# A change to a kernel

A Trainium2 kernel in raw Bass. Each change is traced through the code before it is run; then its result is given, and at the end why.

## The inputs

The reference program's inputs, by name, type and shape:

~~~text
L0_attn_x: float32 [4, 1024, 256]
L0_attn_Wq_down: float32 [256, 1024]
L0_attn_Wk_down: float32 [256, 1024]
L0_attn_Wv_down: float32 [256, 1024]
L0_attn_Wq_up_c: float32 [64, 8]
L0_attn_Wq_up_e: float32 [64, 8]
L0_attn_Wk_up_c: float32 [64, 8]
L0_attn_Wk_up_e: float32 [64, 8]
L0_attn_Wv_up: float32 [64, 16]
L0_attn_Wc: float32 [256, 256]
L0_ffn_router_w: float32 [8, 256]
L0_ffn_router_b: float32 [8]
L0_ffn_temperature: float32 [1]
L0_ffn_wg: float32 [8, 256, 512]
L0_ffn_wp: float32 [8, 256, 512]
L0_ffn_wo: float32 [8, 512, 256]
~~~

## The kernel

This version passes the check below. Parts that the changes do not touch are left out, as marked.

~~~python
import numpy as np
import concourse.bass as bass
from concourse import mybir
from contextlib import ExitStack
from collections import defaultdict
B, T, C, H, L, DH = 4, 1024, 256, 16, 64, 16
N = B * T
E, FF = 8, 512
NU = 16
NB = T // 128
REG = N + 128
ZERO = E * REG
TA, TB, NT = 2 * (B - 1) * NB - E + 1, 2 * (B - 1) * NB + E - 1, 2 * B * NB + E - 1
TC = NT - TA
WSZ = 2 * FF * 2 + 4 * C
STEPS = [(q, kb) for q in range(2) for kb in range(4 * q + 4)]
ROWS = (0, 2, 4, 6, 1, 5, 3, 7)
BANKS = (([(7, 0, 512, 0)], 28, 1), ([(7, 512, 1024, 0)], 29, 1), ([(6, 0, 512, 0)], 15, 1),
         ([(4, 512, 640, 0), (6, 512, 896, 128)], 11, 4), ([(5, 0, 512, 0)], 23, 1),
         ([(1, 0, 256, 0), (5, 512, 768, 256)], 18, 4), ([(4, 0, 512, 0)], 8, 1), ([(3, 0, 512, 0)], 24, 1),
         ([(0, 0, 128, 0), (2, 0, 384, 128)], 3, 4))
MAXES = [(p, *bank) for p in range(2) for bank in BANKS]
FIRST = [7, 8, 16, 17, *range(7), *range(9, 16)]
EDGE = [n for n, (q, kb) in enumerate(STEPS) if kb >= 4 * q]
NEVER, LATE, U, AHEAD, PAIR = 1 << 60, 200, 4608, 3000, 0.55
LANDS, PROJECT, MARGIN = 7000, 100, 1000
FILLS = 128
LAST = ["j", "k", "k1", "k2", "l", "l1", "m", "m1", "n", "o", "p", "p1", "q0", "q1"]
TABLES = {B - 2: ["s", "s1", "s2", "s3", "s4"], B - 1: ["t", "t1", "u", "u1", "u2"]}
class Plan:
    def __init__(self):
        self.order, self.at, self.count = [], {}, defaultdict(int)
        self.bank, self.before, self.left, self.held, self.turn = {}, {}, [None] * 3, [False] * 3, 0
        self.score = {}
    def mark(self, sem, *key):
        self.count[sem] += 1
        self.at[key] = self.count[sem]
    def add(self, *item):
        self.order.append(item)
    def job(self, *key):
        while self.held[self.turn % 3]:
            self.turn += 1
        k = self.turn % 3
        self.turn += 1
        self.held[k] = True
        self.bank[key], self.before[key] = k, self.left[k]
        self.mark("pe_x", "x", *key)
    def sjob(self, *key):
        self.score[key] = len(self.score)
    def emptied(self, who, *key):
        k = self.bank[key]
        self.held[k], self.left[k] = False, (who, *key)
        self.mark("act_x" if who == "A" else "dve_x", "f", *key)
class Model:
    def __init__(self):
        self.now = dict(P=0, A=0, D=0, G=0)
        self.end, self.s, self.x, self.open = {}, [], [], False
    def run(self, engine, ready, took, *key):
        self.now[engine] = max(self.now[engine], ready) + took
        done = self.now[engine] + LATE
        if key:
            self.end[key] = done
        return done
    def of(self, *key):
        return self.end.get(key, NEVER)
    def half(self):
        return NEVER if self.open else self.s[-2] if len(self.s) > 1 else 0
    def banks(self, n=1):
        k = len(self.x) + n - 4
        return self.x[k] if k >= 0 else 0
def width(n):
    q, kb = STEPS[n]
    return 512 - max(0, kb * 128 - q * 512)
PACE = [width(n) + 60 for n in range(12)]
PACE = [p * U / sum(PACE) for p in PACE]
BEFORE = [sum(PACE[:n]) for n in range(12)]
def plan():
    p = Plan()
    add, mark, job, emptied, sjob = p.add, p.mark, p.job, p.emptied, p.sjob
    def fold():
        for i in range(3):
            for a in range(2):
                add("fold", i, a)
                job("fold", i, a)
                emptied("A", "fold", i, a)
        for i in range(3):
            add("we", i)
            job("we", i)
            emptied("D", "we", i)
    t = Model()
    t.end["xt", 0] = 0
    def spaced(begin, end, n):
        return [begin + (end - begin) * i / n for i in range(n)]
    def router_weights():
        yield lambda: 0, -30000
        add("rw", 0)
        job("rw0")
        emptied("D", "rw0")
        job("rw1")
        emptied("A", "rw1")
        e = t.run("P", 0, 700)
        t.x.append(t.run("D", e, 200, "rw0"))
        t.x.append(t.run("A", e, 590, "rw1"))
        yield lambda: t.of("rw1"), -20000
        add("rw", 1)
        job("rw2")
        emptied("D", "rw2")
        t.x.append(t.run("D", t.run("P", 0, 500), 600))
    def projections():
        for u in range(NU):
            when = spaced(U * (u - 3) + PROJECT, U * (u - 3) + PROJECT + 800, 4) if u > 2 else spaced(-40000 + 15000 * u, -39000 + 15000 * u, 4)
            for ch in range(2):
                for kt in range(2):
                    yield (lambda: max(t.half(), t.of("xt", u // 4)) if (not u or parts[u - 1] == 2) and at_step(u, 2 + 2 * ch) else NEVER, lambda: 0)[kt], when[2 * ch + kt]
                    add("pj", u, ch, kt)
                    e = t.run("P", (t.half, lambda: 0)[kt](), 860)
                    t.open = not kt
                    if kt == 0:
                        sjob("pj", u, ch)
                        continue
                    a = t.run("A", e, 480)
                    t.s.append(a)
                    ropes.append((u, ch, 2, max(a, t.of("kq", u - 1) if u else 0) if u < 3 else 0))
    def at_step(u, n):
        return u < 3 or stage[0] >= 24 * (u - 3) + n
    def rotary():
        def due():
            if ropes:
                u, ch, phase, ready = ropes[0]
                if at_step(u, 8 + 2 * ch if phase == 2 else 13 + 3 * ch):
                    return ready
            return NEVER
        while True:
            yield due, -50000
            u, ch, phase, ready = ropes.pop(0)
            add("pj", u, ch, phase)
            if phase == 2:
                for part in "ABC":
                    mark("pool_rope", part, u, ch)
                if ch and u % 4 == 1:
                    t.end["xt", u // 4 + 1] = t.now["P"] + 9000
                if u < 3:
                    t.run("D", ready, 720)
                    ropes.insert(0, (u, ch, 3, t.run("G", ready, 3700) + MARGIN * u))
                else:
                    ropes.append((u, ch, 3, 0))
            else:
                mark("act_part", "h", u, ch)
                mark("pool_rope", "D", u, ch)
                parts[u] += 1
                if u < 3:
                    add("kq", u, ch)
                    t.end["kq", u] = t.run("G", t.run("A", ready, 520), 1225) + LANDS
                    if u == ch == 0:
                        t.end["half",] = t.end["kq", u]
    def stores():
        for u in range(3, NU):
            yield lambda: 0 if parts[u] == 2 and at_step(u, 23) else NEVER, -45000
            for ch in range(2):
                add("kq", u, ch)
            t.end["kq", u] = t.of("s", u - 3) + LANDS
    def values():
        for b in range(B):
            when = spaced(U * (4 * b - 2), U * 4 * b - 1500, 8) if b else spaced(-25000, -24000, 8)
            for i in range(4):
                for h in range(2):
                    yield (lambda: max(t.half(), t.of("rw0"), t.of("xt", b), t.of("pv", 48 * (b - 1) - 1) if b > 1 else 0), lambda: 0)[h], when[2 * i + h]
                    add("v", b, i, h)
                    e = t.run("P", 0 if h else t.half(), 880)
                    t.open = not h
                    if h:
                        t.s.append(t.run("A", e, 680, "v", b))
                    else:
                        sjob("v", b, i)
    def maxima():
        for u in range(NU):
            when = spaced(U * (u - 1) - 1500, U * u - 1700, 20) if u else spaced(-10000, -9000, 20)
            for i in range(len(MAXES)):
                n = i if u else FIRST[i]
                yield lambda: max(t.of("kq", u) if u or i > 3 else t.of("half"), t.banks(2) - 250), when[i]
                add("m", u, n)
                segments = MAXES[n][1]
                edges = sum(k1 == (qb + 1) * 128 for qb, _, k1, _ in segments)
                e = t.run("P", max(t.of("kq", u) if u or i > 3 else t.of("half"), t.banks(2) - 250), 50 + 512 * PAIR + 110 * edges)
                for a in range(2):
                    job("m", u, n, a)
                for a in range(2):
                    emptied("D", "m", u, n, a)
                    t.x.append(t.run("D", e, 600))
            add("mm", u)
            t.run("D", 0, 270, "mm", u)
            yield lambda: max(t.of("mm", u), t.banks()), when[19]
            add("mt", u)
            job("mt", u)
            emptied("D", "mt", u)
            d = t.run("D", t.run("P", max(t.of("mm", u), t.banks()), 110), 400)
            t.x.append(d)
            t.end["m", u] = d + 5000
    def rstd(key):
        mark("rs", "rs", *key)
        add("rs0", *key)
        yield 0.6
        add("rs1", *key)
    def batch_end(b):
        for i in range(5):
            if i < 4:
                add("et", b, i)
                if b < B - 1:
                    sjob("et", b, i)
                else:
                    job("et", b, i)
                    emptied("A", "et", b, i)
                yield 0.8
            if i == 0:
                continue
            for n in (2 * i - 2, 2 * i - 1):
                add("ep", b, n)
                job("ep", b, n)
                emptied("D", "ep", b, n)
                yield 1.0
        yield from rstd(("e", b, 8))
        for i in range(8):
            add("en", b, i)
            yield 0.2
        add("el", b)
    def batch_ends():
        for b in range(B - 1):
            when = spaced(U * (4 * b + 4) + 1500, U * (4 * b + 4) + (U * 2 if b < 2 else U * 1.3), 22)
            for i in range(5):
                if i < 4:
                    yield lambda: max(t.of("ot", 4 * b + 3, 1), t.half()), when[3 * i]
                    add("et", b, i)
                    sjob("et", b, i)
                    a = t.run("A", t.run("P", t.half(), 440), 480, "et", b, i)
                    t.s.append(a)
                if i == 0:
                    continue
                for n in (2 * i - 2, 2 * i - 1):
                    yield lambda: max(t.of("et", b, i - 1), t.banks()), when[3 * i - 2 + n % 2]
                    add("ep", b, n)
                    job("ep", b, n)
                    emptied("D", "ep", b, n)
                    t.x.append(t.run("D", t.run("P", t.banks(), 880), 550))
                    t.run("D", 0, 500)
            mark("rs", "rs", "e", b, 8)
            yield lambda: 0 if still() else NEVER, when[13]
            add("rs0", "e", b, 8)
            d = t.run("A", t.run("D", 0, 200), 400) + 800
            yield lambda: d if still() else NEVER, when[13]
            add("rs1", "e", b, 8)
            d = t.run("D", d, 1600)
            gone = later(1)
            yield lambda: d if still() and gone() else NEVER, when[13]
            add("el", b)
            t.run("D", d, 600, "batch", b)
            gone = later(1)
            for i in range(8):
                yield lambda: d if free() and gone() else NEVER, when[14 + i]
                add("en", b, i)
                gone = later(1)
    def route(hf):
        for r in range(3):
            for part in "abcdefghi":
                add("r", hf, r, part)
                if part in "abgi":
                    mark("act_fn", "fn", hf, r, part)
                if part in "ab":
                    mark("dve_fn", "fv", hf, r, part)
                if part in "dfh":
                    job("r", hf, r, part)
                if part in "egi":
                    emptied("D", "r", hf, r, chr(ord(part) - 1))
                yield 1
        for part in LAST + TABLES.get(hf, []):
            add("r", hf, 3, part)
            if part == "j":
                mark("act_fn", "fn", hf, 3, part)
                mark("dve_fn", "fv", hf, 3, part)
            if part == "n":
                job("r", hf, 3, part)
            if part == "o":
                emptied("D", "r", hf, 3, "n")
            if part == TABLES[B - 1][-1]:
                add("rows")
            yield 1
        for i in range(NB * hf, NB * hf + NB):
            add("sc", hf, i)
            yield 1
    def rows():
        for i, when in enumerate(spaced(U, U * 12, FILLS)):
            yield lambda: 0 if stage[0] else NEVER, when
            add("z", i)
    def free():
        return 8 <= stage[0] % 24 < 15 or stage[0] == 24 * NU - 1
    def still():
        return not 7 <= stage[0] % 24 < 16
    def later(n):
        now = stage[0]
        return lambda: stage[0] >= now + n or stage[0] == 24 * NU - 1
    def routes():
        for b in range(B - 1):
            n, start = 27 + len(LAST) + len(TABLES.get(b, [])), U * (4 * b + 4) + (U * 1.7 if b < 2 else 4800)
            parts, gone = route(b), later(0)
            for i, when in enumerate(spaced(start, start + U * (2.4 if b < 2 else 1.5), n + NB)):
                yield lambda: t.of("batch", b) if gone() and (b == 2 or (free() if i >= n else still())) else NEVER, when
                next(parts)
                gone = later(4 if i == n - 1 else 1)
            next(parts, None)
    def scores():
        for u in range(NU):
            yield lambda: max(t.of("kq", u), t.of("m", u)), U * u
            b = u // 4
            if u >= 14:
                add("fw", u)
            for n in range(12):
                w = width(n)
                for pr in range(2):
                    k = 12 * u + n
                    yield lambda: max(t.half(), t.of("v", b), t.of("pv", k - 3) if k > 2 else 0), U * u + BEFORE[n] + pr * PACE[n] / 2
                    add("s", u, n, pr)
                    stage[0] = 24 * u + 2 * n + pr
                    a = t.run("A", t.run("P", t.half(), 20 + w * PAIR, "s", u), 50 + w * 1.667, "e", k)
                    sjob("s", u, n, pr)
                    t.s.append(a)
                    t.end["p", k] = t.run("G", a, 410) if n in EDGE else a
    def products():
        for u in range(NU):
            for n, (q, kb) in enumerate(STEPS):
                k, g = 12 * u + n, 2 * u + q
                yield lambda: max(t.of("p", k) if t.of("e", k) < NEVER and full(u, n) else NEVER,
                                  t.of("oc", g - 1) if kb == 0 and g else 0,
                                  t.of("ot", *divmod(g - 1, 2)) if kb == 4 * q + 3 and g else 0), U * u + BEFORE[n] + 600
                add("pv", u, n)
                e = t.run("P", t.of("p", k), 60 + width(n) * 1.72, "pv", k)
                if kb == 4 * q + 3:
                    add("oc", u, q)
                    t.run("A", e, 590, "oc", g)
    def full(u, n):
        return ("s", u, n, 1) in p.score
    def outputs():
        for u in range(NU):
            for q in range(2):
                yield lambda: max(t.of("oc", 2 * u + q), t.banks()), U * u + 2304 * q + 2500
                add("ot", u, q)
                job("ot", u, q)
                emptied("D", "ot", u, q)
                t.x.append(t.run("D", t.run("P", max(t.of("oc", 2 * u + q), t.banks()), 440), 750, "ot", u, q))
    def run(gen):
        for _ in gen:
            pass
    ropes, parts, stage = [], defaultdict(int), [0]
    fold()
    streams = [[g, None] for g in (scores(), products(), outputs(), rotary(), stores(), projections(), maxima(), values(), batch_ends(),
                                   router_weights(), rows(), routes())]
    for stream in streams:
        stream[1] = next(stream[0])
    while True:
        heads = [(head[0](), head[1], i) for i, (_, head) in enumerate(streams) if head]
        heads = [h for h in heads if h[0] < NEVER]
        if not heads:
            break
        first = min(h[1] for h in heads if h[1] > -50000) if any(h[1] > -50000 for h in heads) else 0
        soon = [(when, i) for ready, when, i in heads if ready <= t.now["P"] + 40 and when <= first + AHEAD]
        i = min(soon)[1] if soon else min(h for h in heads if h[1] <= first + AHEAD)[2]
        streams[i][1] = next(streams[i][0], None)
    assert all(head is None for i, (_, head) in enumerate(streams) if i != 3)
    add("moe")
    def combine(hf, groups):
        i0 = (0, 24)[hf]
        n1 = i0 + sum(groups)
        add("cw", hf)
        for n in range(i0, min(i0 + 3, n1)):
            add("cg", n)
            yield 1
        for size in groups:
            for i in range(size):
                if i0 + i + 3 < n1:
                    add("cg", i0 + i + 3)
                add("ca", hf, i0 + i, i)
                yield 1
            yield from rstd(("c", hf, size))
            for i in range(size):
                add("co", i0 + i, i)
                mark("act_co" if i % 2 else "dve_co", "co", i0 + i)
                if i % 4 == 3:
                    yield 1
            i0 += size
    def rest():
        yield from batch_end(B - 1)
        yield from route(B - 1)
    early, late = rest(), combine(0, (24,))
    done = [0, 0]
    def other(j):
        if j < TA:
            while done[0] < 2.05 * j:
                done[0] += 1
                next(early, None)
        elif j >= TB + 2:
            while done[1] < 1.8 * (j - TB - 1.5):
                done[1] += 1
                next(late, None)
    def turn_x(j):
        add("tx", j)
        job("tx", j)
        emptied("D", "tx", j)
    def split(j, n):
        add("sp", j, n)
    for j in range(3):
        add("fe", j)
    turn_x(0)
    add("fe", 3)
    split(0, 0)
    split(0, 1)
    for j in range(NT + 2):
        if j + 1 < NT:
            turn_x(j + 1)
            split(j + 1, 0)
        other(j + 0.5)
        if j < NT:
            add("up", j)
        if 1 <= j <= NT:
            add("th", j - 1)
            job("th", j - 1)
            emptied("D", "th", j - 1)
        if j + 1 < NT:
            split(j + 1, 1)
        if j >= 2:
            add("dn", j - 2)
            job("dn", j - 2)
            emptied("A", "dn", j - 2)
        if j + 4 < NT:
            add("fe", j + 4)
        other(j + 1)
    run(late)
    run(combine(1, (8,)))
    return p
class Queue:
    def __init__(self, e):
        self.e, self.past = e, {}
    def wait_ge(self, sem, value):
        if self.past.get(sem.name, 0) < value:
            self.past[sem.name] = value
            self.e.wait_ge(sem, value)
def program(nc, x, xT, wdT, wup_q, wup_k, wup_v, wc, cst, rope, rwT, rb, temp, wg, wp, wo, xs, ys, out):
    f32, f32r, bf, i32 = mybir.dt.float32, mybir.dt.float32r, mybir.dt.bfloat16, mybir.dt.int32
    ALU = mybir.AluOpType
    ACT = mybir.ActivationFunctionType
    AX = mybir.AxisListType.X
    NEG = -3.0e38
# ... lines 450 to 452 left out
    with ctx:
        def sb(name, shape, dt=f32, c=ctx):
            return c.enter_context(nc.sbuf_tensor(name, shape, dt))
        def sem(name):
            return ctx.enter_context(nc.semaphore(name))
# ... lines 458 to 467 left out
        d_xt, d_sw, d_y = ([sem(f"d_{n}{i}") for i in range(2)] for n in ("xt", "sw", "y"))
        d_sc = [sem(f"d_sc{i}") for i in range(B)]
        d_cb = [sem(f"d_cb{i}") for i in range(4)]
        S = [ctx.enter_context(nc.psum_tensor(f"S{i}", [128, 2, 512], f32)) for i in range(2)]
        O = ctx.enter_context(nc.psum_tensor("O", [128, 512], f32))
        X = ctx.enter_context(nc.psum_tensor("X", [128, 3, 512], f32))
        CST = sb("CST", [128, 3, 128])
        ident, upper, ones = (CST[:, i, :] for i in range(3))
        x1 = sb("x1", [128, 32, 256])
        wgt = sb("wgt", [128, 2, 32])
        posi = sb("posi", [128, 2, 32], i32)
        lg = sb("lg", [128, 32, E])
        RBT = sb("RBT", [128, E + 2])
        RW = sb("RW", [128, 2, E])
        eidx, erow, zrow = sb("eidx", [1, NT], i32), sb("erow", [1, NT], i32), sb("zrow", [1, E], i32)
        start, used, filled, begun = (sb(n, [128, E]) for n in ("start", "used", "filled", "begun"))
        RT = sb("RT", [128, 8 * NB * E])
        rt = [RT[:, NB * E * i:NB * E * (i + 1)].rearrange("p (i e) -> p i e", e=E) for i in range(8)]
        rs = [sb(f"rs{i}", [128, NB]) for i in range(8)]
        re_ = [sb(f"re{i}", [128, E]) for i in range(8)]
        rei = sb("rei", [128, E], i32)
        IOT = sb("IOT", [128, TA])
# ... lines 490 to 494 left out
        REV = sb("REV", [128, E])
# ... lines 496 to 499 left out
        WC = sb("WC", [128, 2, C + E])
# ... lines 501 to 506 left out
        def xt_(n):
            return sb(n, [128, 2, T], c=att)
        def kq_(n):
            return sb(n, [128, 2, 2, T], c=att)
# ... lines 511 to 515 left out
        RP = sb("RP", [128, 2, T], c=att)
        WE = sb("WE", [128, 2, 3 * C + E], c=att)
# ... lines 518 to 522 left out
        UP, BM = sb("UP", [128, 3, 32], c=att), sb("BM", [128, 4, 128], bf, c=att)
# ... lines 524 to 526 left out
        with ExitStack() as before:
            FT, WCT = sb("FT", [128, 3, 2, C], c=before), sb("WCT", [128, 2, C], c=before)
        P = sb("P", [128, 2, 3, 2, 512], c=att)
        V1 = sb("V1", [128, 8, H, 17], c=att)
        XT, V, KQ, WD = [XT0, XT1], [V0, V1], [KQ0, KQ1, KQ2], [WD0, WD1, WD2]
        yn = [yn0, yn1[:, :].rearrange("p (i c) -> p i c", i=8)]
        att.close()
        W = sb("W", [128, E * WSZ])
        WH, WL = sb("WH", [128, 3, 2 * FF]), sb("WL", [128, 3, 2 * FF])
# ... lines 536 to 539 left out
        def bank(*key):
            return X[:, pl_.bank[key], :]
        def claim(q, *key):
            was = pl_.before[key]
            if was:
                q.wait_ge(act_x if was[0] == "A" else dve_x, at["f", *was[1:]])
            return bank(*key)
        def half(*key):
            return S[pl_.score[key] % 2]
        def claim_half(q, *key):
            k = pl_.score[key]
            if k >= 2:
                q.wait_ge(act_s, k - 1)
            return half(*key)
        def scored(*key):
            return pl_.score[key] + 1
        def columns(n):
            return *STEPS[n], 512 - width(n), width(n)
        def bcast_e(v, n):
            return v.unsqueeze(2).to_broadcast([128, n, E])
        def route_views(hf):
            nb, ni, i0 = 1, NB, NB * hf
            l = lg[:, i0:i0 + ni, :]
            l4 = l.rearrange("p (b i) e -> p b i e", b=nb)
            R = [r[:, 0:ni, :] for r in rt]
            Q = [r[:, 0:ni] for r in rs]
            Z = [r[:, 0:E] for r in re_]
            Z2 = [r[:, 0:nb * E] for r in re_]
            return nb, ni, i0, l, l4, R, Q, Z, Z2
        def table(j):
            return 1 if j < TA else 2
        def expert(e, j):
            return e.value_load(eidx[0:1, j:j + 1], min_val=0, max_val=E - 1)
        def fetched(j):
            return d_g[j % 3], 16 * (j // 3 + 1)
        def wslot(j, n):
            return (2 * j + n) % 3
        block = ctx.enter_context(nc.Block())
        @block.sync
        def _(e):
# ... lines 580 to 583 left out
            q.wait_ge(dve_init, 1)
            for i, w in enumerate((wup_q, wup_k, wup_v)):
                for a in range(2):
                    e.dma_start(UP[64 * a:64 * a + 64, i, 16 * a:16 * a + 16], w).then_inc(d_w[i], 16)
# ... lines 588 to 594 left out
            def keys(u, ch):
                s = u % 3
                if u >= 3:
                    q.wait_ge(pe_s, scored("s", u - 3, 11, 1))
                q.wait_ge(pe_x, at["x", "fold", 2, 1])
                q.wait_ge(pool_rope, at["D", u, ch])
                qo, ko, cs = (ph, ph, pl), (ph, pl, ph), slice(ch * 512, ch * 512 + 512)
                for sl in range(3):
                    for which, src in ((0, qo[sl]), (1, ko[sl])):
                        for h in range(2):
                            e.dma_start(KQ[s][64 * h + 16 * sl:64 * h + 16 * sl + 16, which, :, cs],
                                        src[64 * which + 32 * h:64 * which + 32 * h + 32, cs]).then_inc(d_kq[s][ch], 16)
# ... lines 607 to 615 left out
            for kind, *a in order:
                if kind == "pj" and a[2] == 1 and a[0] >= 3:
                    u, ch, phase = a
                    q.wait_ge(act_s, scored("pj", u, ch))
# ... lines 620 to 625 left out
                elif kind == "mt":
# ... lines 627 to 631 left out
                    for n in range(2):
                        for h in range(2):
                            e.dma_start(KQ[s][64 * h + 48 + n:64 * h + 49 + n, 0, :, :].rearrange("o p (q t) -> o (p q) t", q=8),
                                        mb[16 * h:16 * h + 16, u % 2, n, :]).then_inc(d_m[s], 16)
                elif kind == "pj" and a[1:] == [1, 2] and a[0] % 4 == 3:
                    b = a[0] // 4
                    e.dma_start(x1[:, 8 * b:8 * b + 8, :], x[b * T:(b + 1) * T, :].rearrange("(i p) c -> p i c", p=128)).then_inc(d_x, 16)
                elif kind == "pj" and a[1:] == [1, 2] and a[0] % 4 == 1 and a[0] // 4 < B - 1:
                    b = a[0] // 4 + 1
                    if b >= 2:
# ... lines 642 to 644 left out
                elif kind == "z":
                    i, = a
                    r = (ZERO + 128) // FILLS
                    e.dma_start(ys[i * r:i * r + r, :], x[0:r, :]).then_inc(d_z, 16)
                elif kind == "rows":
                    q.wait_ge(pool_init, 4)
                    q.wait_ge(dve_eid, 2)
                    zt = yn1[:, 0:C]
                    e.dma_start(xs[ZERO:ZERO + 128, :], zt).then_inc(d_z, 16)
                    for i in range(E):
                        row = e.value_load(zrow[0:1, i:i + 1], min_val=0, max_val=ZERO - 128)
                        e.dma_start(xs[bass.ds(row, 128), :], zt).then_inc(d_z, 16)
                elif kind == "fw":
                    u, = a
# ... lines 659 to 673 left out
                elif kind == "fe":
                    j, = a
                    if j < TA:
                        for b in range(B - 1):
                            q.wait_ge(d_sc[b], 32 * NB)
                    else:
                        q.wait_ge(d_sc[B - 1], 32 * NB)
                        q.wait_ge(d_z, 16 * (FILLS + E + 1))
                    if j >= 3:
                        q.wait_ge(pe_x, at["x", "tx", j - 3])
                    q.wait_ge(dve_eid, table(j))
                    row = e.value_load(erow[0:1, j:j + 1], min_val=0, max_val=ZERO)
                    e.dma_start(xg[:, j % 3, :], xs[bass.ds(row, 128), :]).then_inc(d_g[j % 3], 16)
                elif kind == "dn":
                    j, = a
# ... lines 689 to 692 left out
                    q.wait_ge(act_x, at["f", "dn", j])
                    e.dma_start(ys[bass.ds(row, 128), :], yt[:, j % 2, :]).then_inc(d_y[j % 2], 16)
                elif kind == "co":
                    n, i = a
                    if i % 2:
                        q.wait_ge(act_co, at["co", n])
                    else:
                        q.wait_ge(dve_co, at["co", n])
                    e.dma_start(out[n * 128:(n + 1) * 128, :], x1[:, n, :]).then_inc(d_o, 16)
            q.wait_ge(d_o, 16 * 32)
        @block.tensor
        def _(e):
            q = Queue(e)
            q.wait_ge(d_cst, 32)
            for kind, *a in order:
# ... lines 708 to 765 left out
                elif kind == "m":
                    u, n = a
                    p, segments, slot, many = MAXES[n]
                    for ch in range(2 if any(qb >= 4 or k1 > 512 for qb, _, k1, _ in segments) else 1):
                        q.wait_ge(d_kq[u % 3][ch], 192 * (u // 3 + 1))
                    q.wait_ge(dve_init, 2)
                    for h in range(2):
                        b = claim(q, "m", u, n, h)
                        rows, both = slice(64 * h, 64 * h + 48), slice(64 * h, 64 * h + 64)
                        for qb, k0, k1, c in segments:
                            c1, edge = c + k1 - k0, k1 == (qb + 1) * 128
                            t = e.matmul(b[:, c:c1], KQ[u % 3][rows, 0, p, qb * 128:qb * 128 + 128].bitcast(f32r),
                                         KQ[u % 3][rows, 1, p, k0:k1].bitcast(f32r), start=True, stop=not edge, skip_group_check=True)
                            if edge:
                                e.matmul(b[:, c1 - 128:c1], BM[both, 0, :], BM[both, 2, :], start=False, stop=False, skip_group_check=True)
# ... lines 781 to 787 left out
                elif kind == "s":
# ... lines 789 to 796 left out
                    for h in range(2):
                        rows = slice(64 * h, 64 * h + 50)
                        t = e.matmul(b[:, h, 0:w], KQ[s][rows, 1, pr, kb * 128:kb * 128 + 128].bitcast(f32r),
                                     KQ[s][rows, 0, pr, qh * 512 + off:qh * 512 + 512].bitcast(f32r), start=True, stop=True)
                    t.then_inc(pe_s, 1)
                elif kind == "pv":
# ... lines 803 to 871 left out
                elif kind == "up":
# ... lines 873 to 877 left out
                    for n in range(2):
# ... lines 879 to 881 left out
                        else:
                            q.wait_ge(pool_wl, j + 1)
                        parts = [(kt, l, r) for kt in range(2) for l, r in ((xh, WH), (xh, WL), (xl, WH))]
                        for m, (kt, l, r) in enumerate(parts):
                            t = e.matmul(S[s][:, n, :], l[:, s, kt, :].bitcast(f32r), r[:, w, kt * FF:kt * FF + FF].bitcast(f32r),
# ... lines 887 to 907 left out
        def _(e):
            q = Queue(e)
            e.preload_act_table_set("natural_log_exp_and_others")
            for kind, *a in order:
# ... lines 912 to 999 left out
                elif kind == "sp":
# ... lines 1001 to 1006 left out
                    if 2 * j + n >= 3:
                        q.wait_ge(pe_up, 2 * j + n - 2)
                    e.copy(WH[:, w, :].bitcast(f32r), W[:, bass.ds(ex * WSZ + n * 2 * FF, 2 * FF)]).then_inc(act_w, 1)
                elif kind == "up":
                    j, = a
# ... lines 1012 to 1027 left out
                elif kind == "co":
                    n, i = a
                    if i % 2:
                        q.wait_ge(dve_nm, 5 + (n >= 24))
                        e.activation(x1[:, n, :], x1[:, n, :], ACT.Identity, bias=lnr[3][:, i:i + 1],
                                     scale=lnr[1][:, i:i + 1]).then_inc(act_co, 1)
        @block.vector
        def _(e):
            q = Queue(e)
            chained = 0
            def link(t):
                nonlocal chained
                chained += 1
                t.then_inc(dve_c, 1)
            def linked():
                q.wait_ge(dve_c, chained)
            def red(out, in_, op):
                linked()
                link(e.tensor_reduce(out, in_, AX, op))
            def tt(out, in0, in1, op):
                linked()
                link(e.tensor_tensor(out, in0, in1, op))
            def ts(out, in0, s1, op0):
                linked()
                link(e.tensor_scalar(out, in0, s1, None, op0))
            e.memset(UP[:, :, :], 0.0).then_inc(dve_init, 1)
            e.memset(O[:, :], 0.0)
# ... lines 1055 to 1060 left out
            for kind, *a in order:
                if kind == "we":
# ... lines 1063 to 1073 left out
                    t.then_inc(dve_x, 1)
                elif kind == "rw" and a[0] == 0:
                    q.wait_ge(pe_x, at["x", "rw0"])
                    for kt in range(2):
# ... lines 1078 to 1080 left out
                elif kind == "rw":
                    q.wait_ge(pe_x, at["x", "rw2"])
                    e.tensor_copy(WC[:, :, C:C + E], bank("rw2")[:, 0:2 * E].rearrange("p (c e) -> p c e", c=2)).then_inc(dve_x, 1)
                    link(e.tensor_scalar(RBT[:, E:E + 1], RBT[:, E:E + 1], 0.1, None, ALU.max))
                    linked()
                    link(e.reciprocal(RBT[:, E + 1:E + 2], RBT[:, E:E + 1]))
                    ts(RBT[:, 0:E], RBT[:, 0:E], RBT[:, E + 1:E + 2], ALU.mult)
                elif kind == "pj" and a[2] == 2 and a[0] < 3:
                    u, ch, _ = a
                    q.wait_ge(act_s, scored("pj", u, ch))
# ... lines 1091 to 1112 left out
                elif kind == "mt":
# ... lines 1114 to 1119 left out
                    m = bank("mt", u)[0:32, 0:128]
                    link(e.tensor_scalar(mb[:, s, 0, :].bitcast(f32r), m, -1.0, None, ALU.mult))
                    linked()
                    e.scalar_tensor_tensor(out=mb[:, s, 1, :].bitcast(f32r), in0=m, scalar=-1.0, in1=mb[:, s, 0, :], op0=ALU.mult,
                                           op1=ALU.subtract).then_inc(dve_x, 1)
                elif kind == "ot":
# ... lines 1126 to 1128 left out
                    q.wait_ge(pe_x, at["x", "ot", u, h])
                    if u or h:
                        q.wait_ge(dve_x, at["f", "ot", u if h else u - 1, 1 - h])
                    link(e.reciprocal(rec[:, :, :], v[:, :, :, 16]))
# ... lines 1133 to 1137 left out
                elif kind == "ep":
                    b, n = a
                    z, d, p = x1[:, b * 8 + n, :], lg[:, b * 8 + n, :], n % 2
                    bk = bank("ep", b, n)
                    q.wait_ge(pe_x, at["x", "ep", b, n])
# ... lines 1143 to 1151 left out
                elif kind == "rs0":
# ... lines 1153 to 1156 left out
                    if k > 1:
# ... lines 1158 to 1160 left out
                        else:
                            q.wait_ge(act_co, at["co", 23])
                    e.tensor_scalar(ve, mv[:, 0:n, 1], 1e-5, None, ALU.add).then_inc(dve_ve, 1)
                elif kind == "rs1":
                    n = a[-1]
                    k = at["rs", *a]
                    ve, r, tmp, nm = (lnr[i][:, 0:n] for i in range(4))
                    q.wait_ge(act_ln, 2 * k)
                    link(e.tensor_scalar(ve, ve, -0.5, None, ALU.mult))
                    for _ in range(2):
                        tt(tmp, r, r, ALU.mult)
# ... lines 1172 to 1184 left out
                elif kind == "r":
# ... lines 1186 to 1189 left out
                    def over_i(z):
                        return z.unsqueeze(2).to_broadcast([128, nb, 8, E])
                    def whole(out, count, more):
                        ts(rei[:, :], count, more, ALU.add)
                        ts(rei[:, :], rei[:, :], 7, ALU.arith_shift_right)
                        linked()
                        link(e.tensor_copy(out, rei[:, :]))
                    def grid(v, n, m):
                        return v[0:1, 0:n * m].rearrange("p (n m) -> p n m", m=m)
                    def passed(n, m, upto):
                        linked()
                        link(e.tensor_tensor(grid(RT, n, m), upto[0:1, :].unsqueeze(1).to_broadcast([1, n, m]),
                                             IOT[0:1, 0:n].unsqueeze(2).to_broadcast([1, n, m]), ALU.is_le))
                    def tile_rows(j0, n, m, jump, begin=None):
                        tt(grid(cmpk, n, m), grid(RT, n, m), jump[0:1, :].unsqueeze(1).to_broadcast([1, n, m]), ALU.mult)
                        red(cmps[:, 0:n], grid(cmpk, n, m), ALU.add)
                        linked()
                        link(e.scalar_tensor_tensor(out=cmps[:, 0:n], in0=IOT[0:1, 0:n], scalar=128.0, in1=cmps[:, 0:n], op0=ALU.mult, op1=ALU.add))
                        if begin is not None:
                            ts(cmps[:, 0:n], cmps[:, 0:n], begin[0:1, 0:1], ALU.add)
                        ts(erow[:, j0:j0 + n], cmps[:, 0:n], float(ZERO), ALU.min)
                    def tile_lists(n, m):
                        red(cmps[:, 0:n], grid(RT, n, m), ALU.add)
                    def best(gates, value, hot):
                        red(value, gates, ALU.max)
                        tt(hot, gates, bcast_e(value, ni), ALU.is_equal)
                    def first(hot):
                        tt(R[4], hot, REV[:, :].unsqueeze(1).to_broadcast([128, ni, E]), ALU.mult)
                        red(Q[3], R[4], ALU.max)
                        tt(hot, R[4], bcast_e(Q[3], ni), ALU.is_equal)
                    if step in ("a", "j") and r:
                        q.wait_ge(act_fn, at["fn", hf, r - 1, "i"])
                        if step == "j":
# ... lines 1223 to 1238 left out
                    elif step == "e":
                        q.wait_ge(pe_x, at["x", "r", hf, r, "d"])
                        e.tensor_reduce(cmx[0:nb * E, :], bank("r", hf, r, "d")[0:nb * E, 0:128], AX, ALU.max).then_inc(dve_x, 1)
                        q.wait_ge(dve_x, at["f", "r", hf, r, "d"])
                        e.tensor_scalar(dgm[0:nb * E, 0:nb * E], CST[0:nb * E, 0, 0:nb * E], cmx[0:nb * E, :], None, ALU.mult).then_inc(dve_mask, 1)
                    elif step == "g":
                        q.wait_ge(pe_x, at["x", "r", hf, r, "f"])
# ... lines 1246 to 1302 left out
                    elif step in ("q0", "q1"):
                        f5, s_ = R[5].rearrange("p a b -> p (a b)").rearrange("p (e i) -> p i e", e=E), int(step[1])
                        tt(R[6], R[1 + s_], f5, ALU.mult)
                        red(Q[6], R[6], ALU.add)
                        linked()
                        e.tensor_copy(posi[:, s_, i0:i0 + ni], Q[6]).then_inc(dve_pos, 1)
                    elif step == "s":
                        tt(Z[0], used[:, :], start[:, :], ALU.subtract)
# ... lines 1311 to 1354 left out
                    elif step == "u2":
# ... lines 1356 to 1359 left out
                        linked()
                        e.tensor_scalar(eidx[:, TA:NT], cmps[:, 0:TC], float(E - 1), None, ALU.min).then_inc(dve_eid, 1)
                elif kind == "moe":
                    q.wait_ge(pe_pv, 192)
# ... lines 1364 to 1368 left out
                elif kind == "sp":
                    j, n = a
                    w = wslot(j, n)
                    if n:
# ... lines 1373 to 1375 left out
                        q.wait_ge(act_w, 2 * j + 2)
                        e.tensor_tensor(WL[:, w, :].bitcast(f32r), W[:, bass.ds(ex * WSZ + 2 * FF, 2 * FF)], WH[:, w, :],
                                        ALU.subtract).then_inc(dve_wl, 1)
                elif kind == "up":
# ... lines 1380 to 1389 left out
                elif kind == "cw":
                    for b in (range(B - 1), (B - 1,))[a[0]]:
                        q.wait_ge(d_sc[b], 32 * NB)
                elif kind == "ca":
                    hf, n, i = a
                    z, s = x1[:, n, :], n % 4
                    q.wait_ge(act_ca, n + 1)
                    linked()
# ... lines 1398 to 1405 left out
                elif kind == "co":
                    n, i = a
                    if i % 2 == 0:
                        q.wait_ge(dve_nm, 5 + (n >= 24))
                        e.tensor_scalar(x1[:, n, :], x1[:, n, :], lnr[1][:, i:i + 1], lnr[3][:, i:i + 1], ALU.mult, ALU.add).then_inc(dve_co, 1)
        @block.gpsimd
        def _(e):
            q = Queue(e)
            zero = e.to_reg(0.0)
            e.iota(IOT[:, :], pattern=[[1, TA]], base=0, channel_multiplier=0, allow_small_or_imprecise_dtypes=True).then_inc(pool_init, 1)
            e.iota(REV[:, :], pattern=[[-1, E]], base=E, channel_multiplier=0, allow_small_or_imprecise_dtypes=True).then_inc(pool_init, 1)
            e.iota(start[:, :], pattern=[[REG, E]], base=0, channel_multiplier=0, allow_small_or_imprecise_dtypes=True).then_inc(pool_init, 1)
            for kind, *a in order:
                if kind == "pj":
                    u, ch, phase = a
                    cs = slice(ch * 512, ch * 512 + 512)
                    if phase == 2:
                        q.wait_ge(act_s, scored("pj", u, ch))
                        q.wait_ge(d_c, 80)
                        if u:
                            q.wait_ge(d_kq[(u - 1) % 3][ch], 192 * ((u - 1) // 3 + 1))
                        e.tensor_tensor(t1[:, ch, :], tq[:, ch, :], RP[:, 0, cs], ALU.mult).then_inc(pool_rope, 1)
                        if u < 3:
                            q.wait_ge(dve_swap, 2 * u + ch + 1)
                        else:
                            q.wait_ge(d_sw[ch], 128 * (u - 2))
                        e.tensor_tensor(tr[:, ch, :], tr[:, ch, :], RP[:, 1, cs], ALU.mult).then_inc(pool_rope, 1)
                        q.wait_ge(pool_rope, at["B", u, ch])
                        e.tensor_tensor(t1[:, ch, :], t1[:, ch, :], tr[:, ch, :], ALU.add).then_inc(pool_rope, 1)
                    elif phase == 3:
                        q.wait_ge(act_part, at["h", u, ch])
                        e.tensor_tensor(pl[:, cs].bitcast(f32r), t1[:, ch, :], ph[:, cs], ALU.subtract).then_inc(pool_rope, 1)
                elif kind == "s":
                    u, n, pr = a
                    if n in EDGE:
                        g = 12 * u + n
                        q.wait_ge(act_s, scored("s", u, n, pr))
                        e.affine_select(P[:, pr, g % 3, :, 0:128], P[:, pr, g % 3, :, 0:128], pattern=[[0, 2], [1, 128]],
                                        compare_op=ALU.is_ge, fill=zero, base=0, channel_multiplier=-1).then_inc(pool_tri, 1)
                elif kind == "en":
                    b, i = a
                    q.wait_ge(dve_nm, b + 1)
                    z = x1[:, b * 8 + i, :]
                    e.tensor_scalar(z, z, lnr[1][:, i:i + 1], lnr[3][:, i:i + 1], ALU.mult, ALU.add).then_inc(pool_nrm, 1)
                elif kind == "sc":
                    hf, i = a
                    q.wait_ge(pool_nrm, NB * (hf + 1))
                    q.wait_ge(dve_pos, 2 * hf + 2)
                    for s_ in range(2):
                        e.indirect_dma_start(out=xs, out_offset=bass.IndirectOffsetOnAxis(ap=posi[:, s_, i:i + 1], axis=0),
                                             in_=x1[:, i, :], in_offset=None).then_inc(d_sc[hf], 16)
                elif kind == "rows":
                    q.wait_ge(pe_x, at["x", "et", B - 1, 3])
                    e.memset(yn1[:, 0:C], 0.0).then_inc(pool_init, 1)
                elif kind == "moe":
                    q.wait_ge(pe_pv, 192)
                elif kind == "sp":
                    j, n = a
                    w = wslot(j, n)
                    if n == 0:
                        q.wait_ge(dve_eid, table(j))
                        q.wait_ge(d_fw, 24 * 16)
                        ex = expert(e, j)
                        q.wait_ge(act_w, 2 * j + 1)
                        e.tensor_tensor(WL[:, w, :].bitcast(f32r), W[:, bass.ds(ex * WSZ, 2 * FF)], WH[:, w, :],
                                        ALU.subtract).then_inc(pool_wl, 1)
                elif kind == "cw":
                    hf, = a
                    last = (TB, NT)[hf]
                    for s_ in range(2):
                        q.wait_ge(d_y[s_], 16 * ((last + 1 - s_) // 2))
                    q.wait_ge(dve_pos, 2 * (B - 1 + hf))
                    q.wait_ge(d_z, 16 * (FILLS + E + 1))
                elif kind == "cg":
                    n, = a
                    if n >= 4:
                        q.wait_ge(dve_yg, n - 3)
                    for s_ in range(2):
                        e.indirect_dma_start(out=yg[:, n % 4, s_, :], out_offset=None, in_=ys,
                                             in_offset=bass.IndirectOffsetOnAxis(ap=posi[:, s_, n:n + 1], axis=0)).then_inc(d_cb[n % 4], 16)
_OUT = ((B, T, C), "float32")
def kernel(**inputs):
    import concourse.bacc as bacc
    from concourse.bass_utils import run_bass_kernel_spmd
    a = {k: np.asarray(v) for k, v in inputs.items()}
    c = np.ascontiguousarray
    p = np.arange(128)
    r64 = p[:, None] % 64
    sel = [np.where(p[None, :] == r64 + 64 * i, 1.0, 0.0) for i in range(2)]
    later = [np.where(p[None, :] > r64 + 64 * i, -3.0e38, 0.0) for i in range(2)]
    cst = np.stack([np.eye(128), np.where(p[:, None] < p[None, :], 1.0, 0.0), np.ones((128, 128)), *sel, *later], 1).astype(np.float32)
    inv = (1.0 / np.float32(10000.0) ** (np.arange(0, 8, 2, dtype=np.float32) / np.float32(8))).astype(np.float32)
    fr = np.arange(T, dtype=np.float32)[:, None] * inv[None, :]
    cos, sin = (f(np.concatenate([fr, fr], 1)).astype(np.float32).T for f in (np.cos, np.sin))
    rope = np.zeros((16, 2, T), np.float32)
    rope[:8, 0] = 1.0
# ... lines 1502 to 1505 left out
    rope = c(np.tile(np.repeat(rope[perm], 2, 0), (4, 1, 1)))
# ... lines 1507 to 1518 left out
    aps = {k: nc.dram_tensor(k, v.shape, f32, kind="ExternalInput").ap() for k, v in arrays.items()}
    for n in ("xs", "ys"):
        aps[n] = nc.dram_tensor(n, (ZERO + 128, C), f32, kind="Internal").ap()
    aps["out"] = nc.dram_tensor("out", (N, C), f32, kind="ExternalOutput").ap()
# ... lines 1523 to 1526 left out
~~~

## The check

Each version is built for the chip and then run in the instruction-level simulator with its race detector on. The run must end, and the outputs must be finite and agree with the reference within bounds. A version can fail by a data race, a semaphore race, a deadlock, NaN or inf, wrong values, a read of memory that it has not written, or a refusal by the build. The simulator fills memory that was never written with NaN and refuses most reads of bytes that still belong to an earlier tile.

## Change 1, to the kernel above

~~~diff
--- before.py
+++ after.py
@@ -283,15 +283,16 @@
             if part == TABLES[B - 1][-1]:
                 add("rows")
             yield 1
-        for i in range(NB * hf, NB * hf + NB):
-            add("sc", hf, i)
+    def scatter(hf):
+        for i in range(2 * NB):
+            add("sc", hf, NB * hf + i // 2, i % 2)
             yield 1
     def rows():
         for i, when in enumerate(spaced(U, U * 12, FILLS)):
             yield lambda: 0 if stage[0] else NEVER, when
             add("z", i)
     def free():
-        return 8 <= stage[0] % 24 < 15 or stage[0] == 24 * NU - 1
+        return stage[0] >= 24 * 13 + 8 or not 7 <= stage[0] % 24 < 15
     def still():
         return not 7 <= stage[0] % 24 < 16
     def later(n):
@@ -301,11 +302,19 @@
         for b in range(B - 1):
             n, start = 27 + len(LAST) + len(TABLES.get(b, [])), U * (4 * b + 4) + (U * 1.7 if b < 2 else 4800)
             parts, gone = route(b), later(0)
-            for i, when in enumerate(spaced(start, start + U * (2.4 if b < 2 else 1.5), n + NB)):
-                yield lambda: t.of("batch", b) if gone() and (b == 2 or (free() if i >= n else still())) else NEVER, when
+            for when in spaced(start, start + U * (2.4 if b < 2 else 1.5), n):
+                yield lambda: t.of("batch", b) if gone() and (b == 2 or still()) else NEVER, when
                 next(parts)
-                gone = later(4 if i == n - 1 else 1)
+                gone = later(1)
             next(parts, None)
+            t.end["route", b] = stage[0] + 3
+    def scatters():
+        for b in range(B - 1):
+            gone, parts = later(0), scatter(b)
+            for _ in range(2 * NB):
+                yield lambda: 0 if stage[0] >= t.of("route", b) and gone() and free() or stage[0] == 24 * NU - 1 and b == 2 else NEVER, 0
+                next(parts)
+                gone = later(1 if stage[0] >= 24 * 13 else 2)
     def scores():
         for u in range(NU):
             yield lambda: max(t.of("kq", u), t.of("m", u)), U * u
@@ -351,7 +360,7 @@
     ropes, parts, stage = [], defaultdict(int), [0]
     fold()
     streams = [[g, None] for g in (scores(), products(), outputs(), rotary(), stores(), projections(), maxima(), values(), batch_ends(),
-                                   router_weights(), rows(), routes())]
+                                   router_weights(), rows(), routes(), scatters())]
     for stream in streams:
         stream[1] = next(stream[0])
     while True:
@@ -388,11 +397,12 @@
     def rest():
         yield from batch_end(B - 1)
         yield from route(B - 1)
+        yield from scatter(B - 1)
     early, late = rest(), combine(0, (24,))
     done = [0, 0]
     def other(j):
         if j < TA:
-            while done[0] < 2.05 * j:
+            while done[0] < 2.65 * j:
                 done[0] += 1
                 next(early, None)
         elif j >= TB + 2:
@@ -1448,12 +1458,11 @@
                     z = x1[:, b * 8 + i, :]
                     e.tensor_scalar(z, z, lnr[1][:, i:i + 1], lnr[3][:, i:i + 1], ALU.mult, ALU.add).then_inc(pool_nrm, 1)
                 elif kind == "sc":
-                    hf, i = a
+                    hf, i, s_ = a
                     q.wait_ge(pool_nrm, NB * (hf + 1))
                     q.wait_ge(dve_pos, 2 * hf + 2)
-                    for s_ in range(2):
-                        e.indirect_dma_start(out=xs, out_offset=bass.IndirectOffsetOnAxis(ap=posi[:, s_, i:i + 1], axis=0),
-                                             in_=x1[:, i, :], in_offset=None).then_inc(d_sc[hf], 16)
+                    e.indirect_dma_start(out=xs, out_offset=bass.IndirectOffsetOnAxis(ap=posi[:, s_, i:i + 1], axis=0),
+                                         in_=x1[:, i, :], in_offset=None).then_inc(d_sc[hf], 16)
                 elif kind == "rows":
                     q.wait_ge(pe_x, at["x", "et", B - 1, 3])
                     e.memset(yn1[:, 0:C], 0.0).then_inc(pool_init, 1)
~~~

### Trace

1. The diff, hunk by hunk.
 - `route` loses its `"sc"` loop. A new `scatter(hf)` emits 16 items `("sc", hf, NB*hf + i//2, i%2)`.
 - `free()` changes. It gates the `"en"` items (Pool, `x1`, `lnr`, `pool_nrm`) and now the scatters.
 - `routes` spaces n parts instead of n+NB and records `t.end["route", b]`. A new stream `scatters` emits `"sc"` for b = 0..2 (`posi`, `x1`, `xs`, `d_sc`).
 - The stream list grows by one.
 - `rest` appends `scatter(B - 1)`, and the `other` rate goes from 2.05 to 2.65.
 - The Pool `"sc"` branch issues one indirect DMA per item instead of two.

2. Counts on `d_sc[hf]`. There were 8 items with two DMAs of 16 each, 256 in all. Now 16 items carry one DMA each, again 256. Trips: i=0 gives (8hf, 0), i=1 gives (8hf, 1), i=7 gives (8hf+3, 1), i=15 gives (8hf+7, 1). Each pair of column and `s_` occurs once. The waits `q.wait_ge(d_sc[b], 32 * NB)` ask for 256, the full total, so they identify every increment. The Trainium skill (DMA: Bandwidth & Descriptors) warns that partial counts over shared in-flight DMAs say nothing; no printed wait uses a partial count. All other `order` loops unpack `"sc"` nowhere else in the printed lines.

3. Generator lengths. `route(b)` yields 27 + 14 = 41 times for b = 0, 1 and 46 for b = 2, the same as n. After the nth `next(parts)`, `next(parts, None)` runs it out, and then `t.end["route", b]` is set. `t.of("route", b)` uses the same key, and is NEVER before that. `gone` and `b` are closure variables evaluated while the generator is suspended, so they hold current values.

4. Does every `"sc"` follow its `"q1"` in the order? The condition parses as (stage past route+3, gone, free) or (stage 383 and b == 2). The first branch is safe. The second omits the route test. If stage reached 383 with route 2 unfinished, the sixteen `"sc"` items, with `when` 0, would be placed before the rest of route 2. The Pool branch then waits `q.wait_ge(dve_pos, 2 * hf + 2)`, that is 6, which the two `"q0"/"q1"` copies of batch 2 complete. So the data is guarded; the question is a cycle.

5. Could that Pool wait block something route 2 needs? Pool has no `"r"` branch. The last triangular select, for `("s", 15, 11, 1)`, is emitted with the item that sets stage 383, hence earlier on Pool. The rope work ended before unit 15's scores. The remaining `"pv"`, `"oc"` and `"ot"` items have no Pool branch. After them come `"moe"` and `"sp"`, which lie after every item of route 2 in the order. No cycle arises.

6. Could the second branch place `"sc"` of batch 2 before its `"en"`? That would hang, since `q.wait_ge(pool_nrm, NB * (hf + 1))` needs 24 and Pool itself makes those increments. Batch 2's end starts near stage 288, after unit 11's outputs; its `when` values end at 12U+1500 to 13.3U, about stage 319. `"el"` precedes `"en"`. From stage 320 `free()` is always true, so eight `"en"` items at one per stage finish about stage 330, some fifty stages before 383. Closed. Scatters of batch 2 also start only when batch 1's sixteen are out.

7. The same question for b = 0 and 1. Route parts need `still()`, 15 stages of each 24, one per stage, so 41 parts take over two and a half units after `"el"`. The `"en"` items have 16 free stages per unit under the new `free()` and `when` values ending 2U after the batch. They precede the route's end. `"en"` still follows `"rs1"` in the same generator, so `q.wait_ge(dve_nm, b + 1)` meets an earlier item.

8. Termination of the planner. A scatter head has ready 0 and `when` 0, so `first` drops to 0 at most, and the head itself is in `soon`. After it, `gone()` turns false until the stage moves. At stage 383 `gone()` is true and `free()` is true. For b = 2 the target route+3 may exceed 383, and the second branch supplies that case. For b = 1, the route ends far earlier. The assertion that all heads but index 3 are exhausted holds, as `scatters` is index 12 and completes.

9. Overlap of scatter b with later work. Scatter 0 uses up to 32 or more stages and may run beside batch 1's end and route 1. It reads `x1[:, 0..7, :]` and `posi[:, s_, 0..7]`. Batch 1 writes `x1[:, 8..15, :]` and `posi[:, s_, 8:16]`. Bytes are disjoint. `x1` of a batch is rewritten only in the combine, where the Vector `"cw"` waits that batch's `d_sc` at 256 before its `"ca"`; ScalarE's `"co"` follows `dve_nm`. Closed for those writers.

10. `"en"` against the scatter DMA on the same bytes: `pool_nrm` is incremented by each `tensor_scalar` and waited at NB*(hf+1) before issue. The GPSIMD reference says consecutive Pool instructions are no barrier between cores, and this semaphore wait supplies the order. Later batches only raise the count; since `"en"` items run batch by batch, 8(hf+1) still means batches 0..hf.

11. The reuse of `lnr` by the next `"rs0"` is guarded in lines left out (1158 to 1160); all eight `"en"` still precede the next `"rs0"` in the generator, so no wait there can refer to a later Pool item.

12. The tail. TA = 41, NT = 71. `early` yields 12 + 1 + 8 = 21, then 46, then 16: 83, exhausted at call 84. Calls stop at j = 40.5, where 2.65 × 40.5 = 107.3, enough. The old rate, 83.0, gave 84 calls, just enough as well. The last scatter falls at j about 31.3. `fe(41)`, the first to wait `d_sc[3]`, is added at j = 37, after it. `"rows"` is emitted about call 67, j = 25, so its `d_z` increments also precede `fe(41)` on SP. Tiles below TA wait only `dve_eid` 1 and `d_sc[0..2]`; 6144 assignments leave at least 41 full tiles, so those reads are not of batch 3's rows.

13. PSUM banks. Retimed route parts hold one X bank from `"d"` to `"e"`. `job` skips held banks and `claim` waits on the recorded emptier, computed from the new order. `tx`, `th` and `dn` release at once, so at most one bank stays held in the tail. The S banks are not involved, as batch 3's `"et"` takes a job bank.

14. `"rows"` on SP waits `dve_eid` 2 from `"u2"`, emitted just before it in the order; Pool's memset precedes by `pool_init` 4. The faster rate keeps these relations. `posi` for batch 3 is complete before Pool's `"sc"` by `dve_pos` 8.

15. Weighing. No step produced a fault. The riskiest new access is batch 2's scatter admitted at stage 383 without the route test; `q.wait_ge(dve_pos, 2 * hf + 2)` closes its data side, and the early `"en"` items close the hang. The residual doubt lies in lines left out and the approximate planner timing. The forecast is a pass.

Verdict before the run: it passes the check (chance of passing: 88 in 100).

### Result

The version passed the check. It also gave the right result on a Trainium2 chip.

## Why change 1 passed

A near version deadlocked:

~~~text
DeadlockException: Deadlock detected!
simulate(): machine quiescent with 34 timeline(s) still parked — deadlock:
  core 0 I-11041: parked on SemWait { wait: SyncWait { sync_type: semaphore, id: 153, ant_name: Some("d_g2"), wait_mode: sem_ge_imm, wait_value: Some(224), wait_reg: None }, receive_overhead_ns: 29 }
  core 0 I-15707: parked on SemWait { wait: SyncWait { sync_type: semaphore, id: 100, ant_name: Some("pe_x"), wait_mode: sem_ge_imm, wait_value: Some(831), wait_reg: None }, receive_overhead_ns: 4 }
  core 0 I-20196: parked on SemWait { wait: SyncWait { sync_type: semaphore, id: 114, ant_name: Some("act_xh"), wait_mode: sem_ge_imm
~~~

From that version to this one:

~~~diff
--- before.py
+++ after.py
@@ -403,5 +403,5 @@
     def other(j):
         if j < TA:
-            while done[0] < 2.05 * j:
+            while done[0] < 2.65 * j:
                 done[0] += 1
                 next(early, None)
~~~

The risk is the tail. `early` now has 21 + 46 + 16 = 83 items, where eight two-DMA `"sc"` items made 75 before. Every `"sc"` of batch 3 must reach Pool before Pool meets work that needs tile 41, because `fe(41)` holds the sync queue on `q.wait_ge(d_sc[B - 1], 32 * NB)`, 256.

With `while done[0] < 2.65 * j`, call 83 comes at `other(31)`. `fe(41)` is added at loop index 37 and `tx` 41 at index 40, so all sixteen scatters precede both.

The near version kept 2.05. After `other(40)` it had made 82 calls, so `d_sc[3]` could reach only 240. The last `"sc"` came at `other(40.5)`, behind `turn_x(41)` and `split(41, 0)`. The message shows a wait on `d_g2` for 224, and `fetched(41)` gives exactly that: slot 2, 16 × 14. By the code, Pool then sits before the scatter in `q.wait_ge(act_w, 2 * j + 1)`, 83; the printed part of the message does not show this wait. ScalarE is likely held on tile 41's transpose (`pe_x` 831); its `tx` lines are left out. The cycle closes through `fe(41)`.

The original kernel was safe at 2.05: 75 items end at `other(36.5)`. The rule comes from the code, in-order queues with semaphore waits; the message's `d_g2` wait for 224 agrees with it, though its printed part does not show the wait on `d_sc[3]`.

The trace in hindsight. Step 12 decided it, by placing the last scatter ahead of `fe(41)`. It also holds the main false statement: "The old rate, 83.0, gave 84 calls, just enough as well". The 84 calls are right, but call 83 falls at `other(40.5)`, after `tx` 41, and that order deadlocks. Same step: "The last scatter falls at j about 31.3"; it is 31, since 82 < 82.15. Same step: "Tiles below TA wait only `dve_eid` 1 and `d_sc[0..2]`"; from j = 3 they also wait `pe_x` at `"tx", j - 3`. Step 8's "the head itself is in `soon`" is not always true: a ready `stores` head, with `when` -45000, lowers `first` to -45000 and is picked before the scatter, which does no harm. Step 11 rested on left-out lines, and step 9's claim about other `x1` writers could not be fully read. The pass settles the planner's timing doubts of steps 6 and 8 for this version.

To carry over. When a change adds items to a generator that is paced by a rate, compute where its last item lands in the shared order, and check that it precedes every entry that waits, directly or through another queue, for its increments. Enough calls in total is not enough.
